# Prefetch of all expert-output groups for the final residual sum: staging buffer moved and enlarged, semaphores and waits adjusted

A Trainium2 kernel in raw Bass, reviewed for correctness before it was run.

## The reference

~~~python
import numpy as np
import jax
import jax.numpy as jnp
def _softmax(x, axis=-1):
    return jax.nn.softmax(x, axis=axis)
def _gelu(x):
    return jax.nn.gelu(x, approximate=True)
def _silu(x):
    return jax.nn.silu(x)
def _sigmoid(x):
    return jax.nn.sigmoid(x)
def _layernorm(x, axis=-1, eps=1e-05):
    m = jnp.mean(x, axis=axis, keepdims=True)
    v = jnp.var(x, axis=axis, keepdims=True)
    return (x - m) / jnp.sqrt(v + eps)
def _scatter_add(tgt, idx, src, axis=0):
    return tgt.at[idx].add(src)
def _segment_sum(src, seg, n):
    return jax.ops.segment_sum(src, seg, n)
kernel_name = 'mk_adj_ffn_d1_adj_r2_fab8eb'
def setup_inputs(seed: int=0):
    np.random.seed(seed)
    _w = jnp.asarray
    def _rec_inputs():
        import jax
        import jax.numpy as jnp
        _gk = jax.random.key(seed)
        x = -0.001003 + 1 * jax.random.normal(jax.random.fold_in(_gk, 1), (4096, 128), jnp.float32)
        _w = (1.0 + jnp.arange(4096, dtype=jnp.float32)) ** (-0.5)
        _w = _w / _w.mean()
        _pij = jnp.clip(0.00390625 * _w[:, None] * _w[None, :], 0.0, 1.0)
        _a = jax.random.uniform(jax.random.fold_in(_gk, 2), (4096, 4096)) < _pij
        _af = _a.astype(jnp.float32)
        _af = _af * jax.random.uniform(jax.random.fold_in(_gk, 3), (4096, 4096), jnp.float32, 0.05, 0.999999)
        adj = _af
        return (x, adj)
    x, adj = _rec_inputs()
    def _L0_gnn_setup():
        import jax, jax.numpy as jnp
        import numpy as np
        N = 3072
        HID = 128
        T = 350
        DENSITY = 0.05
        key = jax.random.key(seed)
        k1, k2, k3, k4, k5, k6 = jax.random.split(key, 6)
        h = jax.random.normal(k1, (N, HID), dtype=jnp.float32)
        a = jax.random.uniform(k2, (N, N), dtype=jnp.float32)
        mask = jax.random.uniform(k3, (N, N)) < DENSITY
        adj = jnp.where(mask, a, 0.0)
        simlar = jax.random.normal(k4, (N, N), dtype=jnp.float32)
        s = 1.0 / np.sqrt(HID)
        W_proj = jax.random.uniform(k5, (HID, HID), minval=-s, maxval=s, dtype=jnp.float32)
        b_proj = jnp.zeros((HID,), dtype=jnp.float32)
        W_gcn = jax.random.uniform(k6, (HID, HID), minval=-s, maxval=s, dtype=jnp.float32)
        b_gcn = jnp.zeros((HID,), dtype=jnp.float32)
        return {'h': h, 'adj': adj, 'simlar': simlar, 'W_proj': W_proj, 'b_proj': b_proj, 'W_gcn': W_gcn, 'b_gcn': b_gcn}
    _L0_gnn_all = _L0_gnn_setup()
    _L0_gnn_in = {k: v for k, v in _L0_gnn_all.items() if k in ('W_proj', 'b_proj', 'W_gcn', 'b_gcn')}
    del _L0_gnn_all
    def _L0_ffn_setup():
        import jax, jax.numpy as jnp
        import numpy as np
        B, S, D, H, E, K = (8, 4096, 128, 512, 8, 2)
        key = jax.random.key(seed)
        ks = jax.random.split(key, 7)
        s_in = 1.0 / np.sqrt(D)
        s_hid = 1.0 / np.sqrt(H)
        return {'x': jax.random.normal(ks[0], (B, S, D), dtype=jnp.float32), 'Wg': jax.random.uniform(ks[1], (E, D), jnp.float32, -s_in, s_in), 'bg': jax.random.uniform(ks[2], (E,), jnp.float32, -s_in, s_in), 'W1': jax.random.uniform(ks[3], (E, H, D), jnp.float32, -s_in, s_in), 'b1': jax.random.uniform(ks[4], (E, H), jnp.float32, -s_in, s_in), 'W2': jax.random.uniform(ks[5], (E, D, H), jnp.float32, -s_hid, s_hid), 'b2': jax.random.uniform(ks[6], (E, D), jnp.float32, -s_hid, s_hid)}
    _L0_ffn_all = _L0_ffn_setup()
    _L0_ffn_in = {k: v for k, v in _L0_ffn_all.items() if k in ('Wg', 'bg', 'W1', 'b1', 'W2', 'b2')}
    del _L0_ffn_all
    return {'x': x, 'adj': adj, 'L0_gnn_W_proj': _L0_gnn_in['W_proj'], 'L0_gnn_b_proj': _L0_gnn_in['b_proj'], 'L0_gnn_W_gcn': _L0_gnn_in['W_gcn'], 'L0_gnn_b_gcn': _L0_gnn_in['b_gcn'], 'L0_ffn_Wg': _L0_ffn_in['Wg'], 'L0_ffn_bg': _L0_ffn_in['bg'], 'L0_ffn_W1': _L0_ffn_in['W1'], 'L0_ffn_b1': _L0_ffn_in['b1'], 'L0_ffn_W2': _L0_ffn_in['W2'], 'L0_ffn_b2': _L0_ffn_in['b2']}
def reference(x, adj, L0_gnn_W_proj, L0_gnn_b_proj, L0_gnn_W_gcn, L0_gnn_b_gcn, L0_ffn_Wg, L0_ffn_bg, L0_ffn_W1, L0_ffn_b1, L0_ffn_W2, L0_ffn_b2):
    import jax
    import jax.numpy as jnp
    def _L0_gnn_ref(h, adj, simlar, W_proj, b_proj, W_gcn, b_gcn):
        import jax, jax.numpy as jnp
        import numpy as np
        N = 3072
        HID = 128
        T = 350
        DENSITY = 0.05
        sim = jnp.tanh(adj * simlar)
        filt = sim * (adj > 0).astype(sim.dtype)
        vals, idx = jax.lax.top_k(filt, T)
        nnz = jnp.sum(filt != 0, axis=1)
        keep = jnp.arange(T)[None, :] < nnz[:, None]
        rows = jnp.arange(filt.shape[0])[:, None]
        new_adj = jnp.zeros_like(filt).at[rows, idx].set(jnp.where(keep, vals, 0.0))
        h2 = jnp.tanh(h @ W_proj + b_proj)
        feat = jax.nn.relu(new_adj @ (h2 @ W_gcn) + b_gcn)
        return feat
    def _L0_ffn_ref(x, Wg, bg, W1, b1, W2, b2):
        import jax, jax.numpy as jnp
        import numpy as np
        B, S, D, H, E, K = (8, 4096, 128, 512, 8, 2)
        gate_scores = jnp.einsum('bsd,ed->bse', x, Wg) + bg
        topk_scores, topk_idx = jax.lax.top_k(gate_scores, K)
        topk_probs = jax.nn.softmax(topk_scores, axis=-1)
        combine = jnp.sum(topk_probs[..., None] * jax.nn.one_hot(topk_idx, E, dtype=x.dtype), axis=-2)
        out = jnp.zeros_like(x)
        for e in range(E):
            h = jax.nn.relu(jnp.einsum('bsd,hd->bsh', x, W1[e]) + b1[e])
            y = jnp.einsum('bsh,dh->bsd', h, W2[e]) + b2[e]
            out = out + combine[..., e:e + 1] * y
        return out
    x = x + _L0_gnn_ref(_layernorm(x, axis=-1), adj, adj, L0_gnn_W_proj, L0_gnn_b_proj, L0_gnn_W_gcn, L0_gnn_b_gcn)
    x = x + _L0_ffn_ref(_layernorm(x, axis=-1)[None], L0_ffn_Wg, L0_ffn_bg, L0_ffn_W1, L0_ffn_b1, L0_ffn_W2, L0_ffn_b2)[0]
    return x
_drawn_inputs = setup_inputs
def setup_inputs(seed=0):
    import zlib
    import numpy as np
    out = dict(_drawn_inputs(seed))
    spreads = {'L0_gnn_b_proj': (0.0, 0.1), 'L0_gnn_b_gcn': (0.0, 0.1)}
    factors = {'L0_ffn_b1': 4.119, 'L0_ffn_b2': 3.282}
    for name, (base, spread) in spreads.items():
        noise = np.random.default_rng([zlib.crc32(name.encode()), seed]).standard_normal(out[name].shape)
        drawn = base * np.exp(spread * noise) if base else spread * noise
        out[name] = jnp.asarray(drawn.astype(out[name].dtype))
    for name, factor in factors.items():
        out[name] = (out[name] * factor).astype(out[name].dtype)
    return out
~~~

## The kernel before

This version passed the check below.

Parts that the change does not touch are left out, as marked.

~~~python
import numpy as np
import concourse.bass as bass
from concourse import mybir
from contextlib import ExitStack
P = 128
IW = 512
CK = 4
WS = 128.0
ROW = 130
TS = 256
def gnn_moe_layer(nc, x, adj_tiles, adj_rows, w_proj, b_proj, w_gcn, b_gcn,
                  w_gate, b_gate, w1, b1, w2, b2, out):
    fp32, bf16, fp16, i32 = mybir.dt.float32, mybir.dt.bfloat16, mybir.dt.float16, mybir.dt.int32
    ALU, ACT, AX = mybir.AluOpType, mybir.ActivationFunctionType, mybir.AxisListType
    N, D = x.shape
    C = N // P
    TOPK = 350
    EPS = 1e-5
    E, H = b2.shape[0], w1.shape[2]
    HB = H // P
    NB = N // IW
    NK = C // CK
    NBUF = 4
    R = 4
    SEG = P // R
    STEPS = 15
    SUB = IW // P
    Q = 2 * SUB
    RS = N + TS
    NT = 2 * N // TS + E
    NX = 8
    AHEAD = 2
    NCH = NB * NK
    ORDER = list(range(1, NB // 2 + 1)) + [0] + list(range(NB // 2 + 1, NB))
    START = [19, 27, 35, 43, 49, 55, 61, 67]
    AT_ADD, AT_NORM, AT_TURN, AT_COPY, AT_GATE = 2, 4, 4, 6, 6
    AT_CHOOSE, AT_SECOND, AT_EXP, AT_PLACE, AT_PROB, AT_ASSIGN = 8, 9, 9, 9, 11, 11
    OUT = 3
    FIX = NK + OUT + 1
    STEP0 = FIX + 7
    TIE = STEP0 + STEPS
    END = START[-1] + 14
    NOWHERE = 1 << 20
    xs = nc.dram_tensor("routed_rows", (E * RS + TS, ROW), fp32).ap()
    ys = nc.dram_tensor("expert_rows", (2 * N, D), fp32).ap()
    ctx = ExitStack()
    with ctx:
        ctx.enter_context(nc.allow_low_precision(reason="counts of at most 128 are exact"))
        def sb(name, shape, dt=fp32):
            return ctx.enter_context(nc.sbuf_tensor(name, shape, dt))
        def sem(name):
            return ctx.enter_context(nc.semaphore(name))
        xres = sb("xres", [P, C, D])
        g_sb = sb("g_sb", [P, C, D])
        feat_t = sb("feat_t", [P, N])
        w1h, w1l = sb("w1h", [P, E, H], fp16), sb("w1l", [P, E, H], fp16)
        w2h, w2l = sb("w2h", [P, E, HB, D], fp16), sb("w2l", [P, E, HB, D], fp16)
        wstage = sb("wstage", [P, E * H // 2])
        abuf = sb("abuf", [P, NBUF, CK, IW])
        tbuf = sb("tbuf", [P, NBUF, CK, IW])
        ind = sb("ind", [P, NBUF, CK, IW], bf16)
        aug = sb("aug", [P, 2, 2, SUB, ROW])
        xnt = sb("xnt", [P, IW])
        t_flat = tbuf[:, :, :, :].rearrange("p a b c -> p (a b c)")
        HC = C // 2
        xnorm = [w.bitcast(fp32).rearrange("p (c d) -> p c d", d=D)
                 for w in (w2h[:, :, :, :].rearrange("p e b d -> p (e b d)"),
                           w2l[:, :, :, :].rearrange("p e b d -> p (e b d)"))]
        xnorm_t = feat_t
        h2t = aug[:, :, :, :, :].rearrange("p a b c d -> p (a b c d)")[:, 0:2 * IW].rearrange("p (a i) -> p a i", a=2)
        a_flat = abuf[:, :, :, :].rearrange("p a b c -> p (a b c)")
        xld = a_flat[:, 0:NX * 2 * ROW].rearrange("p (n s w) -> p n s w", n=NX, s=2)
        ysb = a_flat[:, 2560:2560 + NX * TS].rearrange("p (n s d) -> p n s d", n=NX, s=2)
        yin = a_flat[:, 5120:5120 + 4 * IW].rearrange("p (q k c d) -> p q k c d", q=2, k=2, d=D)
        relu = t_flat[:, 0:2 * HB * TS].rearrange("p (q h s) -> p q h s", q=2, h=HB)
        t_half = t_flat[:, 2 * HB * TS:].bitcast(fp16)
        hh = t_half[:, 0:2 * HB * TS].rearrange("p (q h s) -> p q h s", q=2, h=HB)
        hl = t_half[:, 2 * HB * TS:4 * HB * TS].rearrange("p (q h s) -> p q h s", q=2, h=HB)
        xh = t_half[:, 4 * HB * TS:4 * HB * TS + 2 * TS].rearrange("p (q s) -> p q s", q=2)
        xl = t_half[:, 4 * HB * TS + 2 * TS:4 * HB * TS + 4 * TS].rearrange("p (q s) -> p q s", q=2)
        ident = sb("ident", [P, P])
        ones_f = sb("ones_f", [P, P])
        ones_bf = sb("ones_bf", [P, P], bf16)
        before = sb("before", [P, P], bf16)
        same_row = sb("same_row", [P, P], bf16)
        before_row = sb("before_row", [P, P], bf16)
        ones_h = sb("ones_h", [2, P], fp16)
        wp_sb = sb("wp_sb", [P, D])
        wg_sb = sb("wg_sb", [P, D])
        bp_sb = sb("bp_sb", [P, 1])
        bg_sb = sb("bg_sb", [P, 1])
        gate_w = sb("gate_w", [P, E])
        gate_b = sb("gate_b", [1, E])
        b1_sb = sb("b1_sb", [P, E * HB])
        b2_f = sb("b2_f", [2, E, D])
        b2_h = sb("b2_h", [2, E, D], fp16)
        b2_hl = sb("b2_hl", [2, E, D], fp16)
        pidx = sb("pidx", [P, 1], i32)
        is_p1 = sb("is_p1", [2, 1])
        is_p0 = sb("is_p0", [2, 1])
        stats = sb("stats", [P, C, 6])
        mean = sb("mean", [P, C])
        var = sb("var", [P, C])
        rstd = sb("rstd", [P, C])
        tmp = sb("tmp", [P, C])
        rowid = sb("rowid", [P, C], i32)
        rowidf = sb("rowidf", [P, C])
        count = sb("count", [P, C])
        key = sb("key", [P, C])
        keyrow = t_flat[0:1, 0:N]
        keyflag = t_flat[0:1, N:2 * N]
        key0 = sb("key0", [P, SUB])
        keyrow0 = sb("keyrow0", [1, IW])
        flags = sb("flags", [P, C])
        flagged = sb("flagged", [P, 2], bf16)
        nflags = sb("nflags", [1, 2])
        redo_i = sb("redo_i", [1, 1], i32)
        nflag = sb("nflag", [1, 1])
        nrounds = sb("nrounds", [1, 1], i32)
        top = sb("top", [1, 8])
        ids = sb("ids", [1, 8], i32)
        rowval = sb("rowval", [P, P])
        rowsc = sb("rowsc", [P, P])
        rowbf = sb("rowbf", [P, 4, P], bf16)
        rowgt = sb("rowgt", [P, P])
        roweq = sb("roweq", [P, P])
        row_t = sb("row_t", [P, P])
        bits = sb("bits", [P, STEPS, 4], i32)
        thr = sb("thr", [P, 1])
        cand = sb("cand", [P, 4], i32)
        ncand = sb("ncand", [P, 4], bf16)
        okc = sb("okc", [P, 4])
        pair = sb("pair", [P, 2], bf16)
        need = sb("need", [P, 1])
        fixrow = sb("fixrow", [R, D])
        fixed = sb("fixed", [P, R])
        scores = sb("scores", [P, SUB, E])
        masked = sb("masked", [P, SUB, E])
        hit = sb("hit", [P, SUB, E])
# ... lines 140 to 167 left out
        bank = [ctx.enter_context(nc.psum_tensor(f"bank{i}", [P, 512], fp32)) for i in range(8)]
# ... lines 169 to 206 left out
        s_key = sem("s_key")
        s_keyrow = sem("s_keyrow")
        s_nr = sem("s_nr")
        s_fixed = sem("s_fixed")
        s_xre = sem("s_xre")
        s_pool2 = sem("s_pool2")
        s_dve2 = sem("s_dve2")
        s_key0 = sem("s_key0")
        s_keyrow0 = sem("s_keyrow0")
        s_spare = sem("s_spare")
        class RoundSems:
            def __init__(self, v):
                self.ids = sem("s_ids" + v)
                self.rows = sem("s_rows" + v)
                self.chain = sem("s_fdve" + v)
                self.rsq = sem("s_rsq" + v)
                self.val = sem("s_val" + v)
                self.part = sem("s_part" + v)
                self.tot = sem("s_tot" + v)
                self.keep = sem("s_keep" + v)
                self.rt = sem("s_rt" + v)
                self.rtc = sem("s_rtc" + v)
                self.fmm = sem("s_fmm" + v)
                self.frow = sem("s_frow" + v)
                self.ft = sem("s_ft" + v)
                self.fix = sem("s_fix" + v)
        class RouteSems:
            def __init__(self, v):
                self.r1 = sem("s_r1" + v)
                self.x2 = sem("s_x2" + v)
                self.st = sem("s_st" + v)
                self.ns = sem("s_ns" + v)
                self.xn = sem("s_xn" + v)
                self.r2 = sem("s_r2" + v)
                self.xt = sem("s_xt" + v)
                self.ax = sem("s_ax" + v)
                self.r3 = sem("s_r3" + v)
                self.score = sem("s_score" + v)
                self.df = sem("s_df" + v)
                self.ex = sem("s_ex" + v)
                self.oh = sem("s_oh" + v)
                self.meta = sem("s_meta" + v)
                self.r4 = sem("s_r4" + v)
                self.sl = sem("s_sl" + v)
                self.scat = [sem(f"s_scat{i}" + v) for i in range(2)]
        early, general = RoundSems("_early"), RoundSems("_general")
        routed, rerouted = RouteSems(""), RouteSems("_again")
        fixed_early = sem("s_fixed_early")
        s_padb = sem("s_padb")
        s_padd = sem("s_padd")
        s_padr = sem("s_padr")
        s_tab = sem("s_tab")
        s_pads = sem("s_pads")
        s_xl = [sem(f"s_xl{i}") for i in range(NX)]
        s_xp = sem("s_xp")
        s_xh = sem("s_xh")
        s_xlo = sem("s_xlo")
        s_h = sem("s_h")
        s_relu = sem("s_relu")
        s_hs = sem("s_hs")
        s_y = sem("s_y")
        s_yo = sem("s_yo")
        s_sc = [sem(f"s_sc{i}") for i in range(NX)]
        s_yl = [sem(f"s_yl{i}") for i in range(2)]
        s_sum = sem("s_sum")
        s_out = sem("s_out")
        def fetch_rows(eng, f, r):
            eng.wait_ge(f.ids, r + 1)
            eng.sem_inc(s_spare, 1)
            for q in range(R):
                row = eng.value_load(ids[0:1, q:q + 1], min_val=0, max_val=N - 1)
                eng.dma_start(rowval[q * SEG:(q + 1) * SEG, :], adj_rows[bass.ds(row, 1), :]
                              .rearrange("o (s f) -> s (o f)", s=SEG)).then_inc(f.rows, 16)
        def load_experts(nc, eng, g, n):
            return nc.values_load_multi_w_load_instructions(
                tile_ei[0:1, bass.ds(g * NX, n)], engines=[eng.engine], min_val=0, max_val=E - 1,
                skip_runtime_bounds_check_because="tile_ei is min(count, E - 1) of nonnegative counts")[1]
        def ind_on_act(n):
            return n % 4 != 3
        def ind_count(n, on_act):
            return sum(ind_on_act(i) == on_act for i in range(n + 1))
        def read_redo(eng):
            eng.wait_ge(s_redo, 1)
            eng.sem_inc(s_spare, 1)
            return eng.value_load(redo_i[0:1, 0:1], min_val=0, max_val=N)
        def read_rounds(eng):
            eng.wait_ge(s_nr, 1)
            eng.sem_inc(s_spare, 1)
            return eng.value_load(nrounds[0:1, 0:1], min_val=1, max_val=N // R)
        def norm_scale(eng, link, c0, n):
            st, mn, vr, rs, tp = (a[:, c0:c0 + n] for a in (stats, mean, var, rstd, tmp))
            eng.tensor_tensor(mn, st[:, :, 1], st[:, :, 4], ALU.add)
            eng.tensor_tensor(vr, st[:, :, 2], st[:, :, 5], ALU.add)
            link(eng.tensor_tensor(tp, st[:, :, 1], st[:, :, 4], ALU.subtract))
            eng.tensor_scalar(mn, mn, 0.5, None, ALU.mult)
            eng.tensor_scalar(vr, vr, 1.0 / D, EPS, ALU.mult, ALU.add)
            link(eng.tensor_tensor(tp, tp, tp, ALU.mult))
            link(eng.tensor_scalar(tp, tp, 0.25, None, ALU.mult))
            link(eng.tensor_tensor(vr, vr, tp, ALU.add))
            link(eng.tensor_scalar(rs.bitcast(i32), vr.bitcast(i32), -0.5, float(0x5F3759DF), ALU.mult, ALU.add))
            link(eng.tensor_scalar(vr, vr, -0.5, None, ALU.mult))
            for step in range(3):
                link(eng.tensor_tensor(tp, rs, rs, ALU.mult))
                link(eng.tensor_tensor(tp, tp, vr, ALU.mult))
                link(eng.tensor_scalar(tp, tp, 1.5, None, ALU.add))
                last = eng.tensor_tensor(rs, rs, tp, ALU.mult)
                if step < 2:
                    link(last)
            return last
        block = ctx.enter_context(nc.Block())
        @block.sync
        def _(sp):
            for half in range(2):
                sp.dma_start(xres[:, half * HC:(half + 1) * HC, :], x[half * N // 2:(half + 1) * N // 2, :]
                             .rearrange("(c p) d -> p c d", p=P)).then_inc(s_x[half], 16)
            for n in range(NCH):
                if n >= NBUF:
                    sp.wait_ge(s_t, n - NBUF + 1)
                sp.dma_start(abuf[:, n % NBUF, :, :], adj_tiles[n // NK, n % NK, :, :, :]).then_inc(s_a[n % NBUF], 16)
            sp.wait_ge(s_padb, 1)
            sp.dma_start(xs[E * RS:E * RS + TS, :].rearrange("(s p) w -> p s w", p=P), pad[:, :, :]
                         ).then_inc(s_padd, 16)
            redo = read_redo(sp)
            with sp.If(redo > 0):
                sp.wait_ge(routed.xn, NB)
                sp.dma_start(xres[:, :, :], x.rearrange("(c p) d -> p c d", p=P)).then_inc(s_xre, 16)
                sp.wait_ge(s_key, 1)
                sp.dma_start(keyrow.rearrange("o (p t) -> o p t", p=P),
                             key[:, :].rearrange("p (o t) -> p o t", o=1)).then_inc(s_keyrow, 16)
                rounds = read_rounds(sp)
                with sp.Fori(0, rounds) as r:
                    fetch_rows(sp, general, r)
                for i in range(2):
                    sp.wait_ge(rerouted.scat[i], NB // 2 * Q * 16)
            sp.wait_ge(s_padr, 1)
            for e in range(E):
                row = sp.value_load(pad_i[0:1, e:e + 1], min_val=0, max_val=E * RS - TS)
                sp.dma_start(xs[bass.ds(row, TS), :].rearrange("(s p) w -> p s w", p=P), pad[:, :, :]
                             ).then_inc(s_pads, 16)
            sp.wait_ge(s_pads, 16 * E)
            sp.wait_ge(s_padd, 16)
            for i in range(2):
                sp.wait_ge(routed.scat[i], NB // 2 * Q * 16)
            sp.wait_ge(s_tab, 1)
            def load_tile(t, u, first=False):
                if not first:
                    sp.wait_ge(s_sc[u], (t - u) // NX * 32)
                    sp.sem_inc(s_spare, 1)
                row = sp.value_load(tile_ri[0:1, bass.ds(t, 1)], min_val=0, max_val=E * RS)
                sp.dma_start(xld[:, u, :, :], xs[bass.ds(row, TS), :].rearrange("(s p) w -> p s w", p=P)
                             ).then_inc(s_xl[u], 16)
            for u in range(NX):
                load_tile(u, u, first=True)
            with sp.Fori(1, NT // NX) as g:
                for u in range(NX):
                    sp.wait_ge(s_sc[u], g * 32)
                    sp.sem_inc(s_spare, 1)
                    row = sp.value_load(tile_ri[0:1, bass.ds(g * NX + u, 1)], min_val=0, max_val=E * RS)
                    sp.dma_start(xld[:, u, :, :], xs[bass.ds(row, TS), :].rearrange("(s p) w -> p s w", p=P)
                                 ).then_inc(s_xl[u], 16)
            for u in range(AHEAD):
                sp.wait_ge(s_sc[u], NT // NX * 32)
                row = sp.value_load(tile_ri[0:1, NT + u:NT + u + 1], min_val=0, max_val=E * RS)
                sp.dma_start(xld[:, u, :, :], xs[bass.ds(row, TS), :].rearrange("(s p) w -> p s w", p=P)
                             ).then_inc(s_xl[u], 16)
            for u in range(NX):
                sp.wait_ge(s_sc[u], NT // NX * 32)
            for g in range(NK):
                if g >= 2:
                    sp.wait_ge(s_sum, g - 1)
                for k in range(2):
                    sp.dma_start(yin[:, g % 2, k, :, :],
                                 ys[k * N + g * IW:k * N + (g + 1) * IW, :].rearrange("(c p) d -> p c d", p=P)
                                 ).then_inc(s_yl[g % 2], 16)
            sp.wait_ge(s_out, NK * 16)
        @block.gpsimd
        def _(pool):
            chain = [s_pool, 0]
            def link(ins):
                chain[1] += 1
                ins.then_inc(chain[0], 1)
                pool.wait_ge(chain[0], chain[1])
            link(pool.memset(ident[:, :], 0.0))
            pool.affine_select(out=ident[:, :], in_=ident[:, :], compare_op=ALU.not_equal, fill=1.0, base=0,
                               pattern=[[-1, P]], channel_multiplier=1).then_inc(s_ident, 1)
            pool.dma_start(b1_sb[:, :], b1).then_inc(s_small, 16)
            pool.dma_start(gate_w[:, :], w_gate).then_inc(s_small, 16)
            pool.dma_start(gate_b[:, :], b_gate.rearrange("(o e) -> o e", o=1)).then_inc(s_small, 16)
            for i in range(2):
                pool.dma_start(b2_f[i:i + 1, :, :], b2.rearrange("(o e) d -> o e d", o=1)).then_inc(s_small, 16)
            pool.memset(ones_bf[:, :], 1.0)
            pool.memset(ones_f[:, :], 1.0)
            link(pool.memset(ones_h[:, :], 1.0))
            link(pool.affine_select(out=before[:, :], in_=ones_bf[:, :], compare_op=ALU.is_ge, fill=0.0, base=-1,
                                    pattern=[[1, P]], channel_multiplier=-1))
            grid = [[-SEG, R], [0, SEG]]
            link(pool.affine_select(out=same_row[:, :].rearrange("p (r s) -> p r s", r=R),
                                    in_=ones_bf[:, :].rearrange("p (r s) -> p r s", r=R),
                                    compare_op=ALU.is_ge, fill=0.0, base=0, pattern=grid, channel_multiplier=1))
            link(pool.affine_select(out=same_row[:, :].rearrange("p (r s) -> p r s", r=R),
                                    in_=same_row[:, :].rearrange("p (r s) -> p r s", r=R),
                                    compare_op=ALU.is_ge, fill=0.0, base=SEG - 1, pattern=[[SEG, R], [0, SEG]],
                                    channel_multiplier=-1))
            link(pool.tensor_tensor(before_row[:, :], before[:, :], same_row[:, :], ALU.mult))
            pool.iota(rowid[:, :], [[P, C]], base=1, channel_multiplier=1)
            pool.iota(dest[:, :, :], [[N, 2], [P, C]], base=0, channel_multiplier=1)
            pool.iota(eidx_i[:, :, :], [[0, SUB], [-1, E]], base=E, channel_multiplier=0)
            pool.iota(base_i[:, :], [[RS, E]], base=0, channel_multiplier=0)
            pool.iota(tnum_i[:, :, :], [[1, NT + AHEAD], [0, E]], base=0, channel_multiplier=0)
            link(pool.iota(pidx[:, :], [[0, 1]], base=0, channel_multiplier=1))
            for b in range(STEPS):
                for k in range(4):
                    pool.memset(bits[:, b, k:k + 1], k << (2 * (STEPS - 1 - b)))
            pool.memset(pad[:, :, :], 0.0)
            link(pool.memset(ncand[:, :], float(P)))
            pool.memset(pad[:, :, D:D + 1].bitcast(i32), NOWHERE).then_inc(s_padb, 1)
            pool.wait_ge(s_padb, 1)
            pool.tensor_copy(eidx[:, :, :], eidx_i[:, :, :])
            pool.tensor_copy(rowidf[:, :], rowid[:, :])
            pool.tensor_copy(base[:, :], base_i[:, :])
            pool.tensor_copy(tnum[:, :, :], tnum_i[:, :, :])
            link(pool.tensor_copy(is_p1[:, :], pidx[0:2, :]))
            link(pool.tensor_scalar(is_p0[:, :], is_p1[:, :], -1.0, 1.0, ALU.mult, ALU.add))
            pool.wait_ge(s_small, 80)
            link(pool.tensor_scalar(b2_f[:, :, :], b2_f[:, :, :], WS, 0.0, ALU.mult, ALU.add))
            link(pool.tensor_copy(b2_h[:, :, :], b2_f[:, :, :]))
            link(pool.tensor_tensor(b2_f[:, :, :], b2_f[:, :, :], b2_h[:, :, :], ALU.subtract))
            link(pool.tensor_scalar(b2_f[:, :, :], b2_f[:, :, :], is_p1[:, 0:1], 0.0, ALU.mult, ALU.add))
            link(pool.tensor_scalar(b2_hl[:, :, :], b2_h[:, :, :], is_p0[:, 0:1], 0.0, ALU.mult, ALU.add))
            pool.tensor_tensor(b2_hl[:, :, :], b2_hl[:, :, :], b2_f[:, :, :], ALU.add).then_inc(s_const, 1)
            def split_weights():
                halves = 0
                for src, hi, lo in ((w1.rearrange("p e h -> p (e h)"), w1h[:, :, :].rearrange("p e h -> p (e h)"),
                                     w1l[:, :, :].rearrange("p e h -> p (e h)")),
                                    (w2.rearrange("p e b d -> p (e b d)"),
                                     w2h[:, :, :, :].rearrange("p e b d -> p (e b d)"),
                                     w2l[:, :, :, :].rearrange("p e b d -> p (e b d)"))):
                    for half in range(2):
# ... lines 445 to 449 left out
                        if halves == 3:
                            pool.wait_ge(s_tr, NK)
                        pool.wait_ge(s_wst, halves * 16)
                        link(pool.tensor_scalar(wstage[:, :], wstage[:, :], WS, 0.0, ALU.mult, ALU.add))
# ... lines 454 to 492 left out
        def _(dve):
# ... lines 494 to 510 left out
            CHAIN = 2 + 3 * STEPS + 1 + 4 + R
            TOTS = STEPS + 1
# ... lines 513 to 574 left out
            def add_features(i, b, rs):
                dve.wait_ge(rs.r1, i + 1)
                xb = xres[:, b * SUB:(b + 1) * SUB, :]
                dve.tensor_tensor(xb, xb, ps_x2[:, :].rearrange("p (c d) -> p c d", c=SUB), ALU.add
                                  ).then_inc(rs.x2, 1)
                dve.wait_ge(rs.x2, i + 1)
# ... lines 581 to 632 left out
            def counts_out(ib):
                dve.wait_ge(s_pe, (ib + 1) * NK)
                dve.tensor_copy(count[:, ib * SUB:(ib + 1) * SUB], ps_cnt[ib % 2][:, 0:SUB]).then_inc(s_cnt, 1)
            for n in range(END):
# ... lines 637 to 640 left out
                if 0 < n <= NCH and not ind_on_act(n - 1):
                    indicate(n - 1)
                if n >= NK and n % NK == OUT:
                    if n // NK <= NB:
                        counts_out(n // NK - 1)
                if n == FIX:
                    dve.wait_ge(s_const, 1)
# ... lines 648 to 702 left out
                with dve.Fori(0, rounds) as r:
                    pick_rows(general, r, keyrow)
                    square_rows(general, r)
                    for b in range(STEPS):
                        count_candidates(general, r, b)
                        raise_threshold(general, r, b)
                    count_ties(general, r)
                    mask_rows(general, r)
                    rows_turned(general, r)
                    write_features(general, r)
                dve.memset(tmp[:, :], 0.0).then_inc(s_fixed, 1)
                dve.wait_ge(s_fixed, 1)
                dve.wait_ge(s_xre, 16)
                for b in range(NB):
                    add_features(b, b, rerouted)
                    normalise(b, b, rerouted)
                    choose(b, b, rerouted)
                    choose_second(b, b, rerouted)
                    probabilities(b, b, rerouted)
                    assign(b, rerouted)
                chain[:] = before_if
            dve.tensor_copy(pad_i[:, :], base[0:1, :]).then_inc(s_padr, 1)
            first = dve.tensor_tensor(tiles[:, :], base[0:1, :], base_i[0:1, :], ALU.subtract)
            link(first)
            link(dve.tensor_scalar(tiles_i[:, :], tiles[:, :], 1.0 / TS, 0.5 - 0.5 / TS, ALU.mult, ALU.add))
            link(dve.tensor_copy(tiles[:, :], tiles_i[:, :]))
            link(dve.tensor_tensor_scan(ends[:, :], ones_f[0:1, 0:E], tiles[:, :], 0.0, ALU.mult, ALU.add))
            dve.wait_ge(s_split, 4)
            link(dve.tensor_scalar(skip[:, :], tiles[:, :], -float(TS), float(RS), ALU.mult, ALU.add))
            TT = [1, NT + AHEAD, E]
            link(dve.tensor_tensor(past, tnum[:, :, :],
                                   ends[:, :].rearrange("p (o e) -> p o e", o=1).to_broadcast(TT), ALU.is_ge))
            link(dve.tensor_reduce(tile_e[:, :], past, AX.X, ALU.add))
            link(dve.tensor_tensor(jump, past,
                                   skip[:, :].rearrange("p (o e) -> p o e", o=1).to_broadcast(TT), ALU.mult))
            link(dve.tensor_reduce(tile_r[:, :], jump, AX.X, ALU.add))
            link(dve.scalar_tensor_tensor(tile_r[:, :], tnum[:, :, 0], float(TS), tile_r[:, :], ALU.mult, ALU.add))
            dve.tensor_scalar(tile_ei[:, :], tile_e[:, :], float(E - 1), None, ALU.min)
            dve.tensor_scalar(tile_ri[:, :], tile_r[:, :], float(E * RS), None, ALU.min).then_inc(s_tab, 1)
            def cut_x(t, q, fresh=False):
                dve.wait_ge(s_xh, t + 1)
                dve.tensor_tensor(xl[:, q, :], bank[4 + q][:, 0:TS], xh[:, q, :], ALU.subtract).then_inc(s_xlo, 1)
            def cut_h(t, q, fresh=False):
                if not fresh:
                    dve.wait_ge(s_y, t - 1)
                for half in range(2):
                    hb = slice(half * HB // 2, (half + 1) * HB // 2)
                    dve.wait_ge(s_relu, t * HB + (half + 1) * HB // 2)
                    dve.tensor_copy(hh[:, q, hb, :], relu[:, q, hb, :]).then_inc(s_hs, 1)
                    dve.wait_ge(s_hs, t * 4 + half * 2 + 1)
                    dve.tensor_tensor(hl[:, q, hb, :], relu[:, q, hb, :], hh[:, q, hb, :], ALU.subtract
                                      ).then_inc(s_hs, 1)
            cut_x(0, 0)
            cut_x(1, 1)
            for t in range(2):
                cut_h(t, t, fresh=True)
                cut_x(t + 2, t)
            with dve.Fori(1, NT // 2) as g:
                for u in range(2):
                    cut_h(g * 2 + u, u)
                    cut_x(g * 2 + u + 2, u)
            for g in range(NK):
                xb = xres[:, g * CK:(g + 1) * CK, :]
                dve.wait_ge(s_yl[g % 2], (g // 2 + 1) * 32)
                link(dve.tensor_tensor(xb, xb, yin[:, g % 2, 0, :, :], ALU.add))
                dve.tensor_tensor(xb, xb, yin[:, g % 2, 1, :, :], ALU.add).then_inc(s_sum, 1)
        @block.scalar
        def _(act):
            act.dma_start(wp_sb[:, :], w_proj).then_inc(s_w, 16)
            act.dma_start(wg_sb[:, :], w_gcn).then_inc(s_w, 16)
            act.dma_start(bp_sb[:, :], b_proj.rearrange("(p o) -> p o", o=1)).then_inc(s_w, 16)
            act.dma_start(bg_sb[:, :], b_gcn.rearrange("(p o) -> p o", o=1)).then_inc(s_w, 16)
            act.wait_ge(s_w, 64)
            for g in range(NK + 2):
                if g < NK:
                    act.wait_ge(s_tr, g + 1)
                    act.activation(xnorm_t[:, g * IW:(g + 1) * IW], [ps_x2, ps_xn][g % 2][:, :], ACT.Copy
                                   ).then_inc(s_trc, 1)
                if 1 <= g <= NK:
                    act.wait_ge(s_proj, g)
                    if g >= 3:
                        act.wait_ge(s_gp, g - 2)
                    act.activation(h2t[:, (g - 1) % 2, :], bank[6 + (g - 1) % 2][:, :], ACT.Tanh, bias=bp_sb[:, 0:1]
                                   ).then_inc(s_h2, 1)
                if g >= 2:
                    act.wait_ge(s_gp, g - 1)
                    act.activation(g_sb[:, (g - 2) * CK:(g - 1) * CK, :],
                                   ps_feat[g % 2][:, :].rearrange("p (c d) -> p c d", c=CK), ACT.Copy
                                   ).then_inc(s_g, 1)
            def tanh_rows(f, r):
                act.wait_ge(f.rsq, r + 1)
                act.activation(rowval[:, :], rowval[:, :], ACT.Tanh).then_inc(f.val, 1)
            def features_out(f, r):
                act.wait_ge(f.fmm, r + 1)
                act.activation(fixrow[:, :], ps_fixrow, ACT.Copy).then_inc(f.frow, 1)
            def relu_rows(f, r):
                act.wait_ge(f.ft, r + 1)
                act.activation(fixed[:, :], ps_fix, ACT.Relu, bias=bg_sb[:, 0:1]).then_inc(f.fix, 1)
            def copy_norm(i, rs):
                q = i % 2
                act.wait_ge(rs.r2, i + 1)
                if i:
                    act.wait_ge(rs.r3, i)
                act.activation(xnt[:, :], ps_xn[:, :], ACT.Copy).then_inc(rs.xt, 1)
                if i >= 2:
                    act.wait_ge(rs.scat[q], i // 2 * Q * 16)
                act.activation(aug[:, q, 1, :, 0:D], aug[:, q, 0, :, 0:D], ACT.Copy).then_inc(rs.ax, 1)
            def exp_diff(i, rs):
                act.wait_ge(rs.df, i + 1)
                act.activation(ex[:, :], ex[:, :], ACT.Exp).then_inc(rs.ex, 1)
            def feat_out(ib):
                act.wait_ge(s_pe, (ib + 1) * NK)
                act.activation(feat_t[:, ib * IW:(ib + 1) * IW], ps_feat[ib % 2][:, :], ACT.Relu,
                               bias=bg_sb[:, 0:1]).then_inc(s_ev, 1)
            for n in range(END):
                if n < NCH:
                    act.wait_ge(s_sq, n + 1)
                    if n >= NBUF:
                        act.wait_ge(s_pe, n - NBUF + 1)
                    act.activation(tbuf[:, n % NBUF, :, :], abuf[:, n % NBUF, :, :], ACT.Tanh).then_inc(s_t, 1)
                if 0 < n <= NCH and ind_on_act(n - 1):
                    act.wait_ge(s_t, n)
                    act.activation(ind[:, (n - 1) % NBUF, :, :], tbuf[:, (n - 1) % NBUF, :, :], ACT.Sign
                                   ).then_inc(s_ind_a, 1)
                if n >= NK and n % NK == OUT:
                    if n // NK <= NB:
                        feat_out(n // NK - 1)
                if n == FIX:
                    act.wait_ge(s_key0, 1)
# ... lines 832 to 890 left out
            y_out(NT - 1, NX - 1, (NX - 1) % 2)
            for g in range(NK):
                act.wait_ge(s_sum, g + 1)
                act.dma_start(out[g * IW:(g + 1) * IW, :].rearrange("(c p) d -> p c d", p=P),
                              xres[:, g * CK:(g + 1) * CK, :]).then_inc(s_out, 16)
        @block.tensor
        def _(pe):
# ... lines 898 to 902 left out
            pe.wait_ge(s_w, 64)
            for g in range(NK + 2):
                if g < NK:
                    pe.wait_ge(s_xn1, g + 1)
                    if g >= 2:
                        pe.wait_ge(s_trc, g - 1)
                    transposes(lambda cc: xnorm[g * CK // HC][:, (g * CK + cc) % HC, :], [ps_x2, ps_xn][g % 2], s_tr)
                if 1 <= g <= NK:
                    pe.wait_ge(s_trc, g)
                    if g >= 3:
                        pe.wait_ge(s_h2, g - 2)
                    pe.matmul(bank[6 + (g - 1) % 2][:, :], wp_sb[:, :], xnorm_t[:, (g - 1) * IW:g * IW],
                              start=True, stop=True).then_inc(s_proj, 1)
                if g >= 2:
# ... lines 917 to 922 left out
                    last.then_inc(s_gp, 1)
            pe.wait_ge(s_g, NK)
            pe.wait_ge(s_const, 1)
            TOTS = STEPS + 1
# ... lines 927 to 975 left out
            for n in range(END):
                if n < NCH:
                    ib, k, buf = n // NK, n % NK, n % NBUF
                    if k == 0 and ib >= 2:
                        pe.wait_ge(s_ev, ib - 1)
# ... lines 981 to 1093 left out
def kernel(**inputs):
# ... lines 1095 to 1098 left out
    N = adj.shape[0]
    C = N // P
    w1, w2, b1 = a["L0_ffn_W1"], a["L0_ffn_W2"], a["L0_ffn_b1"]
    E, H, D = w1.shape
    laid = {
        "x": a["x"],
        "adj_tiles": adj.reshape(N // IW, IW, C // CK, CK, P).transpose(0, 2, 4, 3, 1),
        "adj_rows": adj,
        "w_proj": a["L0_gnn_W_proj"], "b_proj": a["L0_gnn_b_proj"],
# ... lines 1108 to 1116 left out
    for name, v in laid.items():
        v = np.ascontiguousarray(v)
        arrays["in_" + name] = v
        args.append(nc.dram_tensor("in_" + name, v.shape, mybir.dt.from_np(v.dtype), kind="ExternalInput").ap())
    res = nc.dram_tensor("out_0", a["x"].shape, mybir.dt.float32, kind="ExternalOutput").ap()
# ... lines 1122 to 1125 left out
~~~

## The change

The last phase reads the two routed expert rows of every token back from DRAM and adds them to the residual. Previously two staging slots were recycled, so each load from the third group on waited for the sum two groups earlier. The change gives each of the eight groups its own slot by laying `yin` over the whole of `tbuf`, which the expert phase no longer needs at that point, and gives each group its own semaphore. All sixteen loads can then be issued back to back while the vector engine adds and the scalar engine stores.

~~~diff
--- before.py
+++ after.py
@@ -70,10 +70,10 @@
         h2t = aug[:, :, :, :, :].rearrange("p a b c d -> p (a b c d)")[:, 0:2 * IW].rearrange("p (a i) -> p a i", a=2)
         a_flat = abuf[:, :, :, :].rearrange("p a b c -> p (a b c)")
         xld = a_flat[:, 0:NX * 2 * ROW].rearrange("p (n s w) -> p n s w", n=NX, s=2)
         ysb = a_flat[:, 2560:2560 + NX * TS].rearrange("p (n s d) -> p n s d", n=NX, s=2)
-        yin = a_flat[:, 5120:5120 + 4 * IW].rearrange("p (q k c d) -> p q k c d", q=2, k=2, d=D)
         relu = t_flat[:, 0:2 * HB * TS].rearrange("p (q h s) -> p q h s", q=2, h=HB)
+        yin = t_flat.rearrange("p (g k c d) -> p g k c d", g=NK, k=2, d=D)
         t_half = t_flat[:, 2 * HB * TS:].bitcast(fp16)
         hh = t_half[:, 0:2 * HB * TS].rearrange("p (q h s) -> p q h s", q=2, h=HB)
         hl = t_half[:, 2 * HB * TS:4 * HB * TS].rearrange("p (q h s) -> p q h s", q=2, h=HB)
         xh = t_half[:, 4 * HB * TS:4 * HB * TS + 2 * TS].rearrange("p (q s) -> p q s", q=2)
@@ -266,9 +266,9 @@
         s_hs = sem("s_hs")
         s_y = sem("s_y")
         s_yo = sem("s_yo")
         s_sc = [sem(f"s_sc{i}") for i in range(NX)]
-        s_yl = [sem(f"s_yl{i}") for i in range(2)]
+        s_yl = [sem(f"s_yl{i}") for i in range(NK)]
         s_sum = sem("s_sum")
         s_out = sem("s_out")
         def fetch_rows(eng, f, r):
             eng.wait_ge(f.ids, r + 1)
@@ -371,14 +371,12 @@
                              ).then_inc(s_xl[u], 16)
             for u in range(NX):
                 sp.wait_ge(s_sc[u], NT // NX * 32)
             for g in range(NK):
-                if g >= 2:
-                    sp.wait_ge(s_sum, g - 1)
                 for k in range(2):
-                    sp.dma_start(yin[:, g % 2, k, :, :],
+                    sp.dma_start(yin[:, g, k, :, :],
                                  ys[k * N + g * IW:k * N + (g + 1) * IW, :].rearrange("(c p) d -> p c d", p=P)
-                                 ).then_inc(s_yl[g % 2], 16)
+                                 ).then_inc(s_yl[g], 16)
             sp.wait_ge(s_out, NK * 16)
         @block.gpsimd
         def _(pool):
             chain = [s_pool, 0]
@@ -762,11 +760,11 @@
                     cut_h(g * 2 + u, u)
                     cut_x(g * 2 + u + 2, u)
             for g in range(NK):
                 xb = xres[:, g * CK:(g + 1) * CK, :]
-                dve.wait_ge(s_yl[g % 2], (g // 2 + 1) * 32)
-                link(dve.tensor_tensor(xb, xb, yin[:, g % 2, 0, :, :], ALU.add))
-                dve.tensor_tensor(xb, xb, yin[:, g % 2, 1, :, :], ALU.add).then_inc(s_sum, 1)
+                dve.wait_ge(s_yl[g], 32)
+                link(dve.tensor_tensor(xb, xb, yin[:, g, 0, :, :], ALU.add))
+                dve.tensor_tensor(xb, xb, yin[:, g, 1, :, :], ALU.add).then_inc(s_sum, 1)
         @block.scalar
         def _(act):
             act.dma_start(wp_sb[:, :], w_proj).then_inc(s_w, 16)
             act.dma_start(wg_sb[:, :], w_gcn).then_inc(s_w, 16)
~~~

## The check

The check is the build for the chip, then a run in the instruction-level simulator with its race detector on. The run must end, and the outputs must be finite and agree with the reference within bounds. The ways it can end:

A. it passes
B. a data race: two accesses to the same memory (SBUF, PSUM or DRAM) that nothing orders, a PSUM bank conflict among them
C. a semaphore race: a wait that different increments can meet, or an increment or clear that is not ordered with a wait and can change what the wait sees
D. deadlock or hang: instructions wait on each other for ever, whether the build finds the cycle, the simulator stops, or the run times out
E. NaN or inf turns up in an output or on the way
F. wrong values: finite, but they differ from the reference by more than the check allows
G. a read of memory that was never written or still holds another tile's data, or an access out of bounds
H. the build refuses the kernel: no space, an operand or instruction that the hardware rules do not allow, or a check of the builder such as low-precision accumulation
I. the chip stops the program with an error

## The review, before the run

**Sizes.** N = 4096, so C = 32, NK = 8 and NT = 40. `t_flat` holds 4·4·512 = 8192 floats per partition. `yin` needs 8·2·4·128 = 8192, so it fits exactly with c = 4. Group g covers floats 1024g to 1024g+1023. Each load keeps its shape `[128, 4, 128]`.

**Semaphores.** `s_yl[g]` receives two increments of 16, and `dve.wait_ge(s_yl[g], 32)` asks for both. `s_sum` still rises once per group, and the scalar engine waits for `g + 1`. Dropping SP's `s_sum` wait is sound for slot reuse, because no slot is reused. Six more semaphores should still fit, judging by the visible declarations.

**DRAM.** SP waits for all eight `s_sc[u]` at NT//NX·32 = 160 before it reads `ys`. This is unchanged and covers every scatter.

**What now lies under `yin`.** The old home, `a_flat[5120:7168]`, was clear of `xld` (0–2079) and `ysb` (2560–4607). The new one covers the expert working set:
- `relu`: 0–2047.
- `hh`: 2048–3071.
- `hl`: 3072–4095.
- `xh`: 4096–4351.
- `xl`: 4352–4607, with `xl[:, 1, :]` at 4480–4607.

So the last access to each must be ordered before SP's loads, and SP's only evidence is the completed scatter of tile 39.

- `relu(39)`: read by `cut_h(39)`, which signals `s_hs`. The second matmul, `y_out`, the scatter and `s_sc` follow from it. Ordered.
- `hh`, `hl` of tile 39: read by the second matmul, whose result is what gets scattered. Ordered.
- `xh`, `xl` of tiles 38 and 39: read by the first matmul, upstream of the same chain. Ordered.
- `xh` of tile 41: written ahead, apparently by the scalar engine. The final `y_out(NT - 1, ...)` stands after the loop, so this write should precede it in program order. Likely ordered, though those lines are not shown.
- Earlier users of `tbuf`, including `keyrow` and `keyflag`, precede the expert phase on their engines. Ordered.

**The look-ahead tiles.** AHEAD is 2, and SP loads two extra tiles, 40 and 41. The vector loop `with dve.Fori(1, NT // 2) as g` ends at g = 19. Its last four calls are `cut_h(38, 0)`, `cut_x(40, 0)`, `cut_h(39, 1)`, `cut_x(41, 1)`.

`cut_x(40)` precedes `cut_h(39)` on the same engine, so the tile 39 chain covers it. `cut_x(41)` comes after `cut_h(39)`. It reads `xh[:, 1, :]` (floats 4224–4351) and writes `xl[:, 1, :]` (floats 4480–4607).

Its only announcement is `s_xlo` reaching 42. SP never waits on `s_xlo`. The second matmul of tile 39 needs `s_hs` at 160, which `cut_h(39)` has already supplied. Tile 41 has no matmul of its own, so no consumer has a reason to wait for 42. The next vector instruction after it is the wait on `s_yl[0]`, which signals nothing back to SP.

SP's load of `yin[:, 4, 0, :, :]` writes floats 4096–4607. That overlaps both the read and the write of `cut_x(41)`, and no semaphore path joins them. The old SP wait on `s_sum` would have supplied an edge for g ≥ 2, because the vector engine's first `s_sum` increment comes after `cut_x(41)`. The change removed that wait too.

In time, `cut_x(41)` probably finishes well before group 4's load lands, so the values would probably be right. The access pair is still unordered, which is what a race detector reports.

**Other outcomes.** There is no new wait cycle: the loads depend only on scatters, and the sums only on loads. The arithmetic and order of additions are unchanged, and each slot is fully written before it is read.

**Least trust:** `yin[:, 4, 0]` over `xh`/`xl` against the trailing `cut_x(41, 1)`. What could save it is a wait for `s_xlo` ≥ 42 in the tensor or scalar lines left out.

Chances: A 14%, B 79%, C 2%, D 1%, E 1%, F 1%, G 1%, H 1%, I 0%.

Forecast: B.

## The result

The version failed with a data race.

~~~text
RaceCondition: Single-core race (core 0)
WRITE(tbuf) without proper synchronization with prior op READ(tbuf) which is DVE instruction #792, but this WRITE is only synchronized with DVE instructions through #791. The current op is SDMA packets on HWDGE queue of SP (qSPDynamicHW) engines 0,1,2,3,4,5,6,7,8,9,10,11,12,13,14,15 (#124 on engine 0).
Prior Instruction I-4147 : DVE TensorTensor wait:S[s_xh]>=R[DVE_tmp_4144] out=[dt.float16@tbuf_set+8960:[[16384, 128], [1, 256]]] in=[dt.float32@bank5_set:[[512, 128], [1, 256]], dt.float16@tbuf_set+8448:[[16384, 128], [1, 256]]] op=AluOpType.subtract  update:S[s_xlo]++1
Current Instruction I-740 :  SP DMACopy out=[dt.float32@tbuf_set+4096:[[8192, 128], [128, 4], [1, 128]]] in=[dt.float32@expert_rows_set+262144:[[128, 128], [16384, 4], [1, 128]]] queue=qSPDynamicHW mode=Copy oob_is_err=True cce_op=AluOpType.bypass single_packet=False ant_dge_precooked=True  update:S[s_yl4]+=16
~~~

## The repair

A later version passed the same check. Against the failing version:

~~~diff
--- before.py
+++ after.py
@@ -365,18 +365,20 @@
                     sp.dma_start(xld[:, u, :, :], xs[bass.ds(row, TS), :].rearrange("(s p) w -> p s w", p=P)
                                  ).then_inc(s_xl[u], 16)
             for u in range(AHEAD):
                 sp.wait_ge(s_sc[u], NT // NX * 32)
                 row = sp.value_load(tile_ri[0:1, NT + u:NT + u + 1], min_val=0, max_val=E * RS)
                 sp.dma_start(xld[:, u, :, :], xs[bass.ds(row, TS), :].rearrange("(s p) w -> p s w", p=P)
                              ).then_inc(s_xl[u], 16)
             for u in range(NX):
                 sp.wait_ge(s_sc[u], NT // NX * 32)
+            sp.wait_ge(s_h, (NT + 1) * HB)
+            sp.wait_ge(s_xlo, NT + AHEAD)
             for g in range(NK):
                 for k in range(2):
                     sp.dma_start(yin[:, g, k, :, :],
                                  ys[k * N + g * IW:k * N + (g + 1) * IW, :].rearrange("(c p) d -> p c d", p=P)
                                  ).then_inc(s_yl[g], 16)
             sp.wait_ge(s_out, NK * 16)
         @block.gpsimd
         def _(pool):
             chain = [s_pool, 0]
~~~

## Why

**The lines.** The fault comes from two edits acting together. The change lays the load buffer over the whole of `tbuf`: `yin = t_flat.rearrange("p (g k c d) -> p g k c d", g=NK, k=2, d=D)`. It also drops SP's `sp.wait_ge(s_sum, g - 1)`. After that, the last waits in front of SP's loads of `ys` are `sp.wait_ge(s_sc[u], NT // NX * 32)`, which speak for finished scatters.

**The addresses in the message.**
- The current write is SP's load at float offset 4096 of `tbuf`, four runs of 128. It updates `s_yl4`, and its source offset is 262144 = 2048 rows of 128. That is g = 4, k = 0, and it covers floats 4096–4607.
- The prior instruction subtracts from `bank5`. It reads fp16 elements 8448–8703, which are floats 4224–4351, so `xh[:, 1, :]`. It writes fp16 elements 8960–9215, which are floats 4480–4607, so `xl[:, 1, :]`.
- This is `cut_x(..., 1)`. Its register-held wait places it in the loop. Both its read and its write lie inside the load's range.

**Which trip.** `NT` is 40, so the loop `with dve.Fori(1, NT // 2) as g` ends at g = 19 with `cut_h(38, 0)`, `cut_x(40, 0)`, `cut_h(39, 1)`, `cut_x(41, 1)`. The scatter of tile 39 depends on `cut_h(39, 1)`, which orders every vector instruction up to that point. Every earlier `cut_x(..., 1)` lies before it, so among these calls only `cut_x(41, 1)` can be unordered. The tool says the same: the write is synchronized through vector instruction #791, and the unordered read is #792.

Tile 41 is a look-ahead tile with no scatter. The one signal of `cut_x(41, 1)` is its `s_xlo` increment, and SP did not wait on `s_xlo`. Groups 0 to 3 fill floats 0–4095, which hold `relu`, `hh` and `hl`. This fits the first report falling on group 4.

**The repair.** `sp.wait_ge(s_xlo, NT + AHEAD)` removes the reported race. `s_xlo` rises twice in the first two calls, twice in the short loop and 38 times in the `Fori`, for a total of 42 = `NT + AHEAD`. The 42nd increment is `cut_x(41, 1)` completing. That call itself waits for `s_xh` at 42, so the write of `xh` for tile 41 is ordered as well. This is a real completion wait before the load is issued, so it cures the reported race.

`sp.wait_ge(s_h, (NT + 1) * HB)` waits for 164 = 41 · 4. By its name and count it appears to cover the first-layer matmuls of tile 40, which would read `xh` and `xl` at q = 0, inside the same group 4 load. The lines that raise `s_h` are not shown. Whether the check would pass without this wait was not run.

The per-group semaphores `s_yl[g]` with `dve.wait_ge(s_yl[g], 32)` have nothing to do with the fault, and the repair keeps them. Restoring the old `s_sum` wait would also have ordered group 4 after `cut_x(41, 1)`, because the vector engine's first `s_sum` increment comes later in its stream. That was not run, and it would hold back the prefetch.

## On a chip

It could do harm on a chip, because nothing in the code orders the two; the Trainium skill's architecture overview says engines synchronize only through semaphores. If `cut_x(41, 1)` wrote after the load landed, it would overwrite `yin[:, 4, 0, 3, :]` and spoil output rows 2432–2559. In practice it probably finishes well before the load; no chip run is shown, so this rests on the code and that page.

## The review in hindsight

The forecast and the cause were both right. The deciding step was to list the loop's last four calls and note that "`cut_x(41)` comes after `cut_h(39)`". It then looked for the signal of that call, and found that its only announcement is `s_xlo` reaching 42, on which SP never waits. The review also predicted the exact load, `yin[:, 4, 0, :, :]` over floats 4096–4607, and named the `s_xlo` count of 42 that one of the repair's two waits on SP asks for.

One small flaw remains. For tile 40 the review says "`cut_x(40)` precedes `cut_h(39)` on the same engine, so the tile 39 chain covers it." That argument speaks only of the vector engine's side. It does not ask whether the tensor engine still reads `xh` and `xl` of tile 40. The repair's `s_h` wait for 41 tiles suggests that it does, though the lines that would show it are left out, and no run shows that this access was unordered.

## What to carry to other kernels

When a buffer is moved over memory that an earlier phase used, list the last access to every old view on every engine, and find the semaphore that carries each one to the new writer. A pipeline that runs ahead of its last real item can leave trailing work that no final output depends on, so waiting for the outputs need not cover it. Check that the new writer waits for the full count of every look-ahead stage that touches the memory, or for a signal that itself follows that count, as `s_xlo` at 42 follows `s_xh` at 42 here; the repair here waits for `NT + AHEAD` on `s_xlo` and for `(NT + 1) * HB` on `s_h`.
